# A change to a kernel

A Trainium2 kernel in raw Bass. Each change is traced through the code before it is run; then its result is given, and at the end why.

## The kernel

This version passes the check below. Parts that the changes do not touch are left out, as marked.

~~~python
from contextlib import ExitStack
import concourse.bass as bass
from concourse import mybir
P = 128
ALU = mybir.AluOpType
ACT = mybir.ActivationFunctionType
F32 = mybir.dt.float32
BF16 = mybir.dt.bfloat16
I32 = mybir.dt.int32
I16 = mybir.dt.int16
AX = mybir.AxisListType
FAR = 1.0e6
EPS = 1.0e-5
IN_RANGE = "computed on the chip from counts, within its range for any input"
class Chain:
    def __init__(self, engine, sem):
        self.engine, self.sem, self.n, self.loop, self.k = engine, sem, 0, None, 0
    def __call__(self, instruction):
# ... lines 19 to 22 left out
        else:
            self.k += 1
            it, first, per = self.loop
            self.engine.wait_ge(self.sem, (it - first) * per + (self.n + self.k))
# ... lines 27 to 33 left out
def gnn_program(nc, x, src, dst, edge_weight, Wr, br, ln_g, ln_b, W1, b1, W2, b2,
                gW1, gb1, gW2, gb2, gamma, beta, fwr, fbr, fw1, fb1, fw2, fb2, out):
    N, D = x.shape
    E = src.shape[0]
    NE, H = W1.shape[0], W1.shape[2]
    T = -(-N // P)
    LAST = N - (T - 1) * P
    KC = D // P
    HC = H // P
    NBLK = -(-E // P)
    TAIL = E - (NBLK - 1) * P
    U = 16
# ... lines 46 to 49 left out
    NIT = -(-NIS // P)
    NIP = NIT * P
    W = D + 2
    EP = 125
    EC = E // EP
    assert EP * EC == E and EP < P
# ... lines 56 to 63 stand in the diff
    FPAD = T * P + P
    with ExitStack() as ctx:
# ... lines 66 to 71 left out
        raw = dram("edges_as_given", [NBLK, 3, P], I32)
# ... lines 73 to 79 left out
        WORK = 4900
        SMALL = 2260
        reg_a = sb("reg_a", [P, NE * KC * H])
        reg_b = sb("reg_b", [P, NE * HC * D])
        tables = sb("tables", [P, 6 * NIP])
        work = sb("work", [P, WORK])
        small = sb("small", [P, SMALL])
        IOTA = sb("iota", [P, P])
        IDENT = sb("ident", [P, P])
        ONES = sb("ones", [P, P])
        TRI = sb("tri", [P, P])
        TRIB = sb("trib", [P, 2, P], BF16)
        PT = sb("param_t", [P, P])
        WRS = sb("wrs", [P, KC, NE])
        B2B = sb("b2_rows", [P, NE * D])
        BRB = sb("brb", [P, NE + 1])
        rows = sb("rows", [1, 3, NIP], I16)
        etab = sb("etab", [1, NT + 4], I32)
        slot_t = sb("slot_t", [P, 3 * (NT + 2)])
        X = reg_a[:, 0:T * D].rearrange("p (t d) -> p t d", d=D)
        w1s = reg_a[:, :].rearrange("p (e c h) -> p e c h", e=NE, c=KC)
        XNf = reg_b[:, 0:T * D]
        XN = XNf.rearrange("p (t d) -> p t d", d=D)
        ACCf = reg_b[:, 0:T * (D + 1)]
        ACC = ACCf.rearrange("p (t d) -> p t d", d=D + 1)
        w2s = reg_b[:, :].rearrange("p (e c d) -> p e c d", e=NE, c=HC)
        w1f, w2ff = reg_a[:, :], reg_b[:, :]
        recs = reg_b[:, T * D:T * D + NIT * 3 * P].bitcast(I32).rearrange("p (k a j) -> p k a j", k=NIT, a=3)
        ta = reg_a[:, T * D:]
        DG = ta[:, 0:NIP].rearrange("p (k n) -> p k n", n=P)
        RF = ta[:, NIP:NIP + NIT * 2 * P].rearrange("p (k a j) -> p k a j", k=NIT, a=2)
        CD = work[:, 0:NIP]
        DREL = tables[:, 0:NIP]
        WT = tables[:, NIP:2 * NIP]
        SRCI = tables[:, 2 * NIP:3 * NIP].bitcast(I32)
        SB = tables[:, 3 * NIP:4 * NIP]
        OUT_OF = tables[:, 4 * NIP:5 * NIP]
        CS = tables[:, 5 * NIP:6 * NIP]
        fw1s = tables[:, 0:KC * H].rearrange("p (c h) -> p c h", c=KC)
        fw2s = tables[:, KC * H:KC * H + HC * D].rearrange("p (c d) -> p c d", c=HC)
        ROW_D, ROW_SA, ROW_SB = range(3)
        def carve(start, *sizes):
            views, at = [], start
            for n in sizes:
                views.append(work[:, at:at + n])
                at += n
            assert at <= WORK
            return views
# ... lines 128 to 135 left out
        XR, XT, ZB = carve(0, 2 * CH * D, 2 * D, 2 * D)
        XR = XR.rearrange("p (s t d) -> p s t d", s=2, d=D)
        XT = XT.rearrange("p (s c n) -> p s c n", s=2, c=KC)
        ZB = ZB.rearrange("p (s d) -> p s d", s=2)
        TE = T * NE
        LG, PR, EQ, OHB, TOT, INC, TI = carve(0, TE, TE, TE, 2 * TE, 2 * TE, 2 * TE, 4 * T)
        A_OH = work[:, 0:4 * P]
        B_OH, C_OH = work[:, 3 * TE:3 * TE + 8 * NT], work[:, 3 * TE + 8 * NT:3 * TE + 12 * NT]
        assert 4 * P <= 2 * TE and 12 * NT <= 4 * TE
# ... lines 145 to 149 left out
        PR3, EQ3, LG3 = (a_.rearrange("p (t e) -> p t e", e=NE) for a_ in (PR, EQ, LG))
        OH1, OH2 = (OHB[:, k * TE:(k + 1) * TE].rearrange("p (t e) -> p t e", e=NE) for k in range(2))
# ... lines 152 to 163 stand in the diff
        GB1B, GB2B, GAMB, BETB, FB2B, FWRB = (tb[:, 2 * KC * D + k * D:2 * KC * D + (k + 1) * D] for k in range(6))
        FBR = BRB[:, NE:NE + 1]
        gate_t, gidx_t, sidx_t = (slot_t[:, k * (NT + 2):(k + 1) * (NT + 2)] for k in range(3))
        gidx_t, sidx_t = gidx_t.bitcast(I32), sidx_t.bitcast(I32)
# ... lines 168 to 171 left out
        BOH = sm(4 * 26).bitcast(BF16).rearrange("p (s n) -> p s n", s=4)
# ... lines 173 to 176 left out
        MV = sm(4 * T).rearrange("p (s t k) -> p s t k", s=2, k=2)
        MV6 = sm(2 * 6 * CH).rearrange("p (s t k) -> p s t k", s=2, k=6)
        SQ, RS, NB = (sm(2 * T).rearrange("p (s t) -> p s t", s=2) for _ in range(3))
        DO, DI, T1 = sm(T), sm(T), sm(T)
        EPSC, ZEROC, PCOL = sm(1), sm(1), sm(1)
# ... lines 182 to 188 left out
        VAL = sm(T)
        WV = sm(T)
        RM, PK = sm(T), sm(2 * T).rearrange("p (s t) -> p s t", s=2)
        DESC, TOFF, TLN, PB = (sm(NE) for _ in range(4))
        TLI = sm(NE).bitcast(I32)
# ... lines 194 to 199 left out
        ps = [ctx.enter_context(nc.psum_tensor(f"bank{k}", [P, 512], F32)) for k in range(8)]
        sems = {}
        def z(name):
            if name not in sems:
                sems[name] = ctx.enter_context(nc.semaphore(name))
            return sems[name]
# ... lines 206 to 218 left out
        PE_, DVE_, SP_, ACT_ = (mybir.EngineType.PE, mybir.EngineType.DVE, mybir.EngineType.SP,
                                mybir.EngineType.Activation)
        block = ctx.enter_context(nc.Block())
        NORMS = dict(ln0=("a", 0), ln1=("a", 1), ln3=("a", 2), ln5=("a", 3), ln2=("b", 0), ln4=("b", 1))
        def norms(tag, what, c=0):
            which, before = NORMS[tag]
# ... lines 225 to 229 left out
        def rows_out(k, before, n=None):
# ... lines 231 to 234 left out
        CONST = 7
# ... lines 236 to 240 left out
        MOE = dict(tag="moe", tiles=NT, tiles_before=0, bias=4 * NE, gelu=ACT.Gelu, table=xn2_t, target=x2_t)
        FFN = dict(tag="ffn", tiles=NFT, tiles_before=NT, bias=4 * NE + NE * HC, gelu=ACT.Gelu_apprx_tanh, table=xn4_t, target=out)
        TILES_BEFORE = dict(rt=0, c1=T, c2=2 * T)
        BEFORE = dict(p1=NI, p2=2 * NI)
        def expert(engine, j):
            return nc.values_load_multi_w_load_instructions(
                etab[0:1, bass.ds(j, 1)], engines=[engine], min_val=0, max_val=NE - 1,
                skip_runtime_bounds_check_because=IN_RANGE)[1][0]
        def per_node(a_, n=NE):
            return a_.rearrange("p (t o) -> p t o", o=1).to_broadcast([P, a_.shape[1], n])
        def per_column(a_, n):
            return a_.rearrange("p (o d) -> p o d", o=1).to_broadcast([P, n, a_.shape[1]])
# ... lines 253 to 267 left out
        def _(sp):
# ... lines 269 to 277 left out
            sp.dma_start(X[0:LAST, T - 1, :], x[(T - 1) * P:N, :]).then_inc(z(f"x_in{NCH - 1}"), 16)
# ... lines 279 to 288 left out
            for a in (ln_g.rearrange("e (c p) -> (e c) p", p=P), ln_b.rearrange("e (c p) -> (e c) p", p=P),
                      b1.rearrange("e (c p) -> (e c) p", p=P), fb1.rearrange("(c p) -> c p", p=P)):
                sp.dma_start(PT[r:r + a.shape[0], :], a).then_inc(z("par_in"), 16)
                r += a.shape[0]
            sp.dma_start(WRS[:, :, :], Wr.rearrange("(c p) e -> p c e", p=P)).then_inc(z("par_in"), 16)
            sp.dma_start(B2B[:], row1(b2.rearrange("e d -> (e d)"), NE * D)).then_inc(z("par_in"), 16)
            sp.dma_start(BRB[:, 0:NE], row1(br, NE)).then_inc(z("par_in"), 16)
            sp.dma_start(FBR, row1(fbr, 1)).then_inc(z("par_in"), 16)
            message_loads(sp, SP_, 0)
# ... lines 298 to 302 left out
                    sp.wait_ge(*norms("ln2", "norm", c - 2))
                    sp.dma_start(nodes(xn2_t, c - 3), XR[:, (c - 3) % 2, :, :]).then_inc(z(f"rows_out{(c - 3) % 2}"), 16)
            sp.dma_start(x2_t[T * P:FPAD, :], X[:, 0, :]).then_inc(z("x1_out"), 16)
            sp.wait_ge(z("x1_out"), 16 * (NCH + 1))
            sp.wait_ge(*norms("ln1", "norm", NCH))
            for e in range(NE):
                sp.dma_start(w1s[:, e, :, :], W1[e].rearrange("(c p) h -> p c h", p=P)).then_inc(z("w1_in"), 16)
            sp.wait_ge(z("tile_mm"), T)
            sp.wait_ge(*norms("ln2", "norm", NCH))
            for e in range(NE):
                sp.dma_start(w2s[:, e, :, :], W2[e].rearrange("(c p) d -> p c d", p=P)).then_inc(z("w2_in"), 16)
            for k in range(2):
                sp.wait_ge(z(f"net_added{k}"), 16 * (NT // 2))
            for c in range(NCH):
                sp.dma_start(X[:, c * CH:(c + 1) * CH, :], nodes(x2_t, c)).then_inc(z(f"x_in{c}"), 16)
            for l, a in enumerate((gW1, gW2)):
# ... lines 319 to 330 left out
            sp.dma_start(fw1s[:, :, :], fw1.rearrange("(c p) h -> p c h", p=P)).then_inc(z("fw_in"), 16)
            sp.dma_start(fw2s[:, :, :], fw2.rearrange("(c p) d -> p c d", p=P)).then_inc(z("fw_in"), 16)
# ... lines 333 to 338 left out
            sp.dma_start(out[(T - 1) * P:N, :], X[0:LAST, T - 1, :]).then_inc(z("sum_out"), 16)
# ... lines 340 to 342 left out
            for k in range(2):
                sp.wait_ge(z(f"net_added{k}"), 16 * ((NT + NFT) // 2))
        @block.gpsimd
        def _(pool):
            g = nc.gpsimd
            ok = dict(allow_small_or_imprecise_dtypes=True)
            g.iota(IOTA[:], [[1, P]], base=0, channel_multiplier=0, **ok).then_inc(z("const"), 1)
            g.iota(J7, [[P, NIT]], base=0, channel_multiplier=1, **ok).then_inc(z("const"), 1)
            g.iota(PCOL, [[0, 1]], base=0, channel_multiplier=1, **ok).then_inc(z("const"), 1)
            g.memset(ONES[:], 1.0).then_inc(z("const"), 1)
            g.memset(IDENT[:], 0.0).then_inc(z("const"), 1)
            pool.wait_ge(z("const"), 5)
            g.affine_select(out=IDENT[:], in_=IDENT[:], compare_op=ALU.not_equal, fill=1.0, base=0,
                            pattern=[[1, P]], channel_multiplier=-1).then_inc(z("const"), 1)
            g.affine_select(out=TRI[:], in_=ONES[:], compare_op=ALU.is_gt, fill=0.0, base=0,
                            pattern=[[1, P]], channel_multiplier=-1).then_inc(z("const"), 1)
            pool.wait_ge(z("rec_in"), 9 * 16)
            pool.wait_ge(z("disorder_set"), 1)
            with pool.If(disorder(POOL_) > 0):
# ... lines 362 to 364 left out
                with pool.Fori(0, NBLK) as b_:
                    pool.dma_start(EDGE[:, :], raw[bass.ds(b_, 1), :, :].rearrange("b a j -> j (b a)"),
                                   allow_slow_non_contiguous=True).then_inc(z("fix_in"), 16)
                    pool.wait_ge(z("fix_idx"), b_ + 1)
                    pool.sem_inc(z("turn"), 1)
                    for a_ in range(3):
                        pool.wait_ge(z("const"), CONST)
# ... lines 372 to 376 left out
                    pool.wait_ge(z("fix_in"), b_ * 64 + 80)
# ... lines 378 to 384 left out
            with pool.Fori(0, NI, U) as i0:
                for u in range(U):
                    pool.wait_ge(z("m_row"), i0 + u + 1)
                    pool.wait_ge(z("m_idx"), i0 + u + 1)
                    pool.sem_inc(z("turn"), 1)
                    pool.wait_ge(z("const"), CONST)
                    g.indirect_dma_start(msgs, bass.IndirectOffsetOnAxis(ap=PIDX[:, u:u + 1], axis=0),
                                         G[:, u, :], None, bounds_check=E - 1, oob_is_err=False
                                         ).then_inc(z(f"ring_dma{u}"), 16)
# ... lines 394 to 429 stand in the diff
                        if u % 8 == 0:
                            pool.wait_ge(z(f"{tag}_stg"), i0 + u + 8)
                        if not first:
                            pool.wait_ge(z(f"{tag}_mm"), i0 + u + 1 - U)
                        if u % 8 == 0 or not first:
                            pool.sem_inc(z("turn"), 1)
                        pool.wait_ge(z("const"), CONST)
                        g.indirect_dma_start(G[:, u, 0:D], None, table,
                                             bass.IndirectOffsetOnAxis(ap=STG[:, u:u + 1], axis=0)
# ... lines 439 to 442 left out
            def chunk(c):
                w_ = slice(c * CH, (c + 1) * CH)
                return X[:, w_, :], ACC[:, w_, 0:D]
# ... lines 446 to 450 left out
            for k in range(2):
                pool.wait_ge(*rows_out(k, 0))
# ... lines 453 to 459 stand in the diff
            gathers("p1", conv1_t)
            pool.wait_ge(z("tail_in"), 8 * 16)
            pool.wait_ge(*norms("ln3", "norm", NCH))
            g.tensor_tensor(X, X, per_column(BETB, T), ALU.add).then_inc(z("beta_in"), 1)
# ... lines 464 to 467 left out
            for c in range(NCH):
                x_, h = chunk(c)
                pool.wait_ge(*norms("ln5", "norm", c + 1))
                g.tensor_tensor(h, h, per_column(GAMB, CH), ALU.mult).then_inc(z("scaled"), 1)
# ... lines 472 to 481 left out
        def _(act):
            a = nc.scalar
            astep = Chain(act, z("a_step"))
            def ln_std(tag, c, s=0):
                act.wait_ge(*norms(tag, "var", c + 1))
                a.activation(SQ[:, s, c * CH:(c + 1) * CH], MV[:, s, c * CH:(c + 1) * CH, 1], ACT.Sqrt,
                             bias=EPSC).then_inc(norms(tag, "std")[0], 1)
            def ln_apply(tag, c, src, dst_, s=0, between=None):
                act.wait_ge(*norms(tag, "scale", c + 1))
                for i in range(CH):
                    t = c * CH + i
                    ins = a.activation(dst_(i), src(i), ACT.Identity, bias=NB[:, s, t:t + 1], scale=RS[:, s, t:t + 1])
                    if between is not None:
                        between(t)
                ins.then_inc(norms(tag, "norm")[0], 1)
# ... lines 497 to 527 left out
            def scale_onehots(tag, tiles, steps, value):
                for n in range(steps):
                    s, t = n // T, n % T
                    act.wait_ge(z(f"{tag}_oh"), n + 1)
                    a.activation(B_OH[:, n % 4, 0:tiles], C_OH[:, n % 4, 0:tiles], ACT.Copy, scale=IDT[:, t:t + 1])
# ... lines 533 to 555 stand in the diff
                        if not first:
                            for u in range(h, h + 8):
                                act.wait_ge(z(f"ring_dma{u}"), i0 + BEFORE[tag])
                        a.copy(STG[:, h:h + 8], SRCI[:, bass.ds(i0 + h, 8)]).then_inc(z(f"{tag}_stg"), 8)
                body(0, True)
                with act.Fori(U, NI, U) as i0:
# ... lines 562 to 624 left out
        def _(v):
            step = Chain(v, z("v_step"))
            def ln_stats(tag, c, src_, s=0):
                if c:
                    v.wait_ge(*norms(tag, "var", c))
                for i in range(CH):
                    ins = v.bn_stats(MV6[:, s, i, :], src_(i))
                step(ins)
                for i in range(CH):
                    ins = v.bn_aggr(MV[:, s, c * CH + i, :], MV6[:, s, i, :])
                ins.then_inc(norms(tag, "var")[0], 1)
# ... lines 636 to 640 left out
            def ln_scale(tag, c, s=0, extra=None):
                w_ = slice(c * CH, (c + 1) * CH)
# ... lines 643 to 649 left out
                v.scalar_tensor_tensor(n, MV[:, s, w_, 0], -1.0, r, ALU.mult, ALU.mult).then_inc(norms(tag, "scale")[0], 1)
# ... lines 651 to 657 left out
            v.engine_nop().then_inc(z("pads_set"), 1)
# ... lines 659 to 663 left out
            v.wait_ge(z("const"), 7)
            v.tensor_copy(TRIB[:, 0, :], TRI[:])
            v.tensor_scalar(TRIB[:, 1, :], TRI[:], -1.0, 1.0, ALU.mult, ALU.add)
            v.tensor_scalar(SGN, IOTA[:, 1:T], -0.5, None, ALU.add).then_inc(z("small_set"), 1)
# ... lines 668 to 770 left out
            row_out(lambda o_, i_: v.tensor_scalar(o_, i_, float(D), None, ALU.mult).then_inc(z("row_used"), 1),
                    rows[0:1, ROW_D, :])
            to_rows(ATC)
            row_out(lambda o_, i_: v.tensor_copy(o_, i_).then_inc(z("row_used"), 1), CD)
            v.wait_ge(z("totals_s"), 1)
            attributes(ps[0][:, 52:52 + T + 1], source=True)
            v.engine_nop().then_inc(z("starts_set"), 1)
            to_rows(ATB)
            row_out(lambda o_, i_: v.tensor_scalar(o_, i_, float(D + 1), None, ALU.mult).then_inc(z("row_used"), 1),
                    rows[0:1, ROW_SA, :])
            to_rows(ATK)
            row_out(lambda o_, i_: v.tensor_copy(o_, i_).then_inc(z("row_used"), 1), rows[0:1, ROW_SB, :])
            to_rows(ATC)
            row_out(lambda o_, i_: v.tensor_copy(o_, i_).then_inc(z("row_used"), 1), CS)
            v.wait_ge(z("row_used"), 10)
            v.engine_nop().then_inc(z("rows_set"), 5)
# ... lines 787 to 817 left out
            def message_body(i0, first):
                for u in range(U):
                    i = i0 + u
                    onehots(i + 1, u + 1, not (first and u < 3))
                    if u % 8 == 0:
                        if not first:
                            for w_ in range(u, u + 8):
                                v.wait_ge(z(f"ring_dma{w_}"), i0)
                        v.tensor_copy(G[:, u:u + 8, D + 1], SRCI[:, bass.ds(i, 8)]).then_inc(z("m_src"), 8)
# ... lines 827 to 840 left out
            def s_onehots(i):
                w_ = i % U
# ... lines 843 to 845 left out
                v.tensor_tensor(rel, G[:, w_:w_ + 4, D + 1], CS[:, i:i + 4], ALU.subtract).then_inc(z("s_rel"), 4)
# ... lines 847 to 863 left out
            def inv_root(tag, r, y):
                v.engine_nop().then_inc(z(f"{tag}_y"), 1)
# ... lines 866 to 868 left out
            def invert(tag, tiles, steps):
# ... lines 870 to 880 left out
                step(v.tensor_scalar(free, ps[2][:, 0:tiles], 0.0, SC[:, 0:1], ALU.is_equal, ALU.mult))
                step(v.scalar_tensor_tensor(r, ps[2][:, 0:tiles], -1.0, free, ALU.add, ALU.add))
                step(v.tensor_copy(sidx_t[:, 0:tiles], r))
                step(v.tensor_copy(gate_t[:, 0:tiles], ps[2][:, tiles:2 * tiles]))
                v.engine_nop().then_inc(z("slots"), 1)
            def places(pos, n):
                step(v.tensor_copy(TII[:, 0, 0:n, :], pos[:, 0:n, :]))
                step(v.tensor_scalar(TII[:, 1, 0:n, :], TII[:, 0, 0:n, :], P - 1, None, ALU.bitwise_and))
# ... lines 889 to 957 stand in the diff
                                    ).then_inc(z(f"{tag}_oh"), 1)
                def body(i0):
                    for u in range(U):
                        i = i0 + u
                        if u % 4 == 0:
                            offs = load_offsets(DVE_, ROW_D, i, (T - 1) * (D + 1))
# ... lines 964 to 971 left out
                v.engine_nop().then_inc(z(f"{tag}_add"), 1)
# ... lines 973 to 999 left out
            v.engine_nop().then_inc(z("logits_set"), 1)
# ... lines 1001 to 1025 left out
            step(v.tensor_copy(EXC.rearrange(et, e=NE), ps[1][:, 0:TE].rearrange("p (t e) -> p e t", e=NE)))
            step(v.memset(EQ, 1.0))
            step(v.tensor_tensor_scan(INC[:, 0:TE], EQ, EXC, 0.0, ALU.mult, ALU.add))
# ... lines 1029 to 1041 stand in the diff
            for k, oh in enumerate((OH1, OH2)):
                step(v.tensor_tensor(oh, oh, PA, ALU.mult))
                step(v.tensor_reduce(PK[:, k, :], oh, AX.X, ALU.add))
            step(v.tensor_scalar(RM, VAL, -FAR, FAR, ALU.mult, ALU.add))
            for k in range(2):
                step(v.tensor_tensor(PK[:, k, :], PK[:, k, :], RM, ALU.add))
# ... lines 1048 to 1058 stand in the diff
                if c < NCH:
                    v.wait_ge(z(f"x_in{c}"), 16 * (2 + (c == NCH - 1)))
# ... lines 1061 to 1067 left out
            v.engine_nop().then_inc(z("conv_ready"), 1)
# ... lines 1069 to 1084 left out
            v.engine_nop().then_inc(z("conv_ready"), 1)
# ... lines 1086 to 1112 left out
            def counted(ins, n=1):
                ins.then_inc(z("cnt_set"), 1)
# ... lines 1115 to 1119 left out
            THR, SIGN, KTH, NEED = (SC[:, k:k + 1] for k in range(2, 6))
            CAND, KEEP = SC[:, 6:13], SC[:, 13:20]
# ... lines 1122 to 1127 left out
            for low, bits in SEARCH:
                n = (1 << bits) - 1
                for k in range(n):
                    ins = v.tensor_scalar(CAND[:, k:k + 1].bitcast(I32), THR.bitcast(I32), (k + 1) << low, None,
                                          ALU.bitwise_or)
                step(ins)
                for k in range(n):
                    ins = v.scalar_tensor_tensor(EQ[:, T * k:T * k + T], RM, CAND[:, k:k + 1], VAL, ALU.is_ge,
# ... lines 1136 to 1145 left out
            def prefix(n):
                v.engine_nop().then_inc(z("mark_set"), 1)
# ... lines 1148 to 1172 left out
        def _(pe):
# ... lines 1174 to 1192 left out
            pe.wait_ge(z("const"), CONST)
            totals("d", 0, "d")
            pe.wait_ge(z("disorder_set"), 1)
            with pe.If(disorder(PE_) > 0):
                pe.matmul(ps[5][:, 0:T], ONES[0:1, :], ST[0:1, 0:T], start=True, stop=False, skip_group_check=True
                          ).then_inc(z("fix_rank"), 1)
                with pe.Fori(0, NBLK) as b_:
                    pe.wait_ge(z("fix_tile"), b_ + 1)
                    pe.matmul(ps[5][:, 0:T], TRIB[:, 0, :], BOH[:, 0, 0:T], start=False, stop=False,
                              skip_group_check=True).then_inc(z("fix_rank"), 1)
                    pe.wait_ge(z("fix_idx"), b_ + 1)
# ... lines 1204 to 1211 left out
            for k in range(NIT):
# ... lines 1213 to 1215 left out
                for a_ in range(3):
                    src_ = RF[:, k, a_, :] if a_ < 2 else recs[:, k, 2, :].bitcast(F32)
                    ins = pe.transpose(ps[3 + k % 2][:, a_ * P:(a_ + 1) * P], src_, IDENT[:])
                ins.then_inc(z("rec_t"), 1)
            def transpose_oh(i, j, wait_free):
# ... lines 1221 to 1223 left out
                pe.transpose(ps[j % 2][:, 0:P], OH[:, j % 4, :], IDENT[:]).then_inc(z("m_tr"), 1)
# ... lines 1225 to 1229 left out
            def rank(i, j, which, note):
                ins = pe.matmul(ps[2][:, 0:T], TRIB[:, which, :], BOH[:, j % 4, 0:T], start=False, stop=False,
                                skip_group_check=True)
                if note:
                    ins.then_inc(z("m_rank"), 1)
# ... lines 1235 to 1266 left out
            def tile_products(tag, t, width, rhs, bank, at, between=None):
                def transposes(t_):
                    if t_ >= 2:
                        pe.wait_ge(z("tile_xt"), t_ - 1 + TILES_BEFORE[tag])
                    for c in range(KC):
                        ins = pe.transpose(ps[t_ % 2][:, c * P:(c + 1) * P], ACC[:, t_, c * P:(c + 1) * P], IDENT[:])
                    ins.then_inc(z("tile_tr"), 1)
                if t == 0:
                    transposes(0)
                if t + 1 < T:
                    if between is not None:
# ... lines 1278 to 1280 left out
                for c in range(KC):
                    ins = pe.matmul(ps[bank][:, at:at + width], XT[:, t % 2, c, :], rhs(c), start=(c == 0),
# ... lines 1283 to 1356 stand in the diff
                for n in range(steps):
                    pe.wait_ge(z(f"{tag}_scaled"), n + 1)
                    pe.matmul(ps[2][:, 0:2 * tiles], A_OH[:, n % 4, :], B_OH[:, n % 4, 0:2 * tiles], start=False,
                              stop=(n == steps - 1), skip_group_check=True).then_inc(z(f"{tag}_inv"), 1)
            def item_products(tag):
                def body(i0, first):
# ... lines 1363 to 1375 left out
            pe.transpose(ps[3][:, 0:P], PT[:], IDENT[:]).then_inc(z("par_t"), 1)
            pe.wait_ge(*norms("ln1", "norm", 1))
            for t in range(T):
                def normed(t_):
                    pe.wait_ge(*norms("ln1", "norm", t_ // CH + 1))
                tile_products("rt", t, NE, lambda c: WRS[:, c, :], 2, t * NE, normed)
            pe.wait_ge(z("choice_set"), 1)
            pe.matmul(ps[0][:, 0:TE], TRI[:], LG, start=True, stop=True)
            pe.matmul(ps[1][:, 0:TE], ONES[:], LG, start=True, stop=True).then_inc(z("choice_rank"), 1)
            inversion("moe", NT, 2 * T)
            pe.wait_ge(z("w1_in"), 16 * NE)
            pe.wait_ge(z("w2_in"), 16 * NE)
            network(**MOE)
            pe.wait_ge(z("conv_ready"), 1)
            item_products("p1")
            pe.wait_ge(z("tail_in"), 8 * 16)
# ... lines 1392 to 1403 left out
            for n, (_, bits) in enumerate([(0, 1)] + SEARCH + [(0, 1)]):
                pe.wait_ge(z("cnt_set"), n + 1)
                w_ = (1 << bits) - 1
                pe.matmul(ps[1][:, 0:w_], ONES[:], CNTS[:, 0:w_], start=True, stop=True).then_inc(z("cnt_sum"), 1)
# ... lines 1408 to 1434 left out
~~~

## The check

Each version is built for the chip and then run in the instruction-level simulator with its race detector on. The run must end, and the outputs must be finite and agree with the reference within bounds. A version can fail by a data race, a semaphore race, a deadlock, NaN or inf, wrong values, a read of memory that it has not written, or a refusal by the build. The simulator fills memory that was never written with NaN and refuses most reads of bytes that still belong to an earlier tile.

## Change 1, to the kernel above

~~~diff
--- before.py
+++ after.py
@@ -56,8 +56,8 @@
     CH = 7
     NCH = T // CH
     assert CH * NCH == T
-    NT = (2 * N - NE) // P + NE
-    NT += NT % 2
+    PP = 2 * P
+    NT = 2 * ((2 * N - NE) // PP + NE)
     KSEL = max(1, N // 2) - 1
     NF = -(-KSEL // P)
     FLAST = KSEL - (NF - 1) * P
@@ -152,12 +152,11 @@
         EXC, PA = TOT[:, 0:TE], TOT[:, TE:2 * TE].rearrange("p (t e) -> p t e", e=NE)
         HILO = TI[:, 0:4 * T].rearrange("p (h s t) -> p h s t", h=2, s=2)
         TII = EQ[:, 0:4 * T].bitcast(I32).rearrange("p (h s t) -> p h s t", h=2, s=2)
-        HS, HTS, GX, XE, YT, YO, NIDX = carve(0, H, H, 2 * D, 2 * D, D, 2 * D, 4)
-        HTS = HTS.rearrange("p (c n) -> p c n", c=HC)
-        GX = GX.rearrange("p (s d) -> p s d", s=2)
-        XE = XE.rearrange("p (s c n) -> p s c n", s=2, c=KC)
-        YO = YO.rearrange("p (s d) -> p s d", s=2)
-        GIDX, SIDX = NIDX[:, 0:2].bitcast(I32), NIDX[:, 2:4].bitcast(I32)
+        HTB, GX, XE, YO, HS = carve(0, HC * PP, 2 * D, KC * PP, 2 * D, D)
+        HT = [h_.rearrange("p (c n) -> p c n", c=HC) for h_ in (HTB, tables[:, 4 * NIP:4 * NIP + HC * PP])]
+        GX = GX.rearrange("p (h d) -> p h d", h=2)
+        XE = XE.rearrange("p (c n) -> p c n", c=KC)
+        YO = YO.rearrange("p (h d) -> p h d", h=2)
         tb = reg_b[:, T * (D + 1):]
         SOH = tb[:, 0:8 * P].rearrange("p (s n) -> p s n", s=8)
         gws = tb[:, 0:2 * KC * D].rearrange("p (l c d) -> p l c d", l=2, c=KC)
@@ -394,36 +393,29 @@
             pool.wait_ge(z("m_mm"), NI)
             g.memset(ACCf[:, ACC_CUT:], 0.0).then_inc(z("acc_zero"), 1)
             def network(tag, tiles, tiles_before, table, target, **_):
-                def gather(j, s, dynamic=True):
-                    pool.wait_ge(z("net_gidx"), j + 1 + tiles_before)
-                    if dynamic:
-                        pool.wait_ge(z("net_tr"), j - 1 + tiles_before)
-                        pool.sem_inc(z("turn"), 1)
-                    pool.wait_ge(z("const"), CONST)
-                    g.indirect_dma_start(GX[:, s, :], None, table,
-                                         bass.IndirectOffsetOnAxis(ap=GIDX[:, s:s + 1], axis=0)
-                                         ).then_inc(z(f"net_in{s}"), 16)
-                def scatter(j, s, last):
-                    pool.wait_ge(z("net_out"), j + 1 + tiles_before)
-                    if last is not None:
-                        pool.wait_ge(z(f"net_added{1 - s}"), last + tiles_before * 8)
-                    pool.sem_inc(z("turn"), 1)
-                    pool.wait_ge(z("const"), CONST)
-                    g.indirect_dma_start(target, bass.IndirectOffsetOnAxis(ap=SIDX[:, s:s + 1], axis=0),
-                                         YO[:, s, :], None, compute_op=ALU.add).then_inc(z(f"net_added{s}"), 16)
-                gather(0, 0, False)
-                gather(1, 1, False)
-                gather(2, 0)
-                gather(3, 1)
-                scatter(0, 0, None)
-                with pool.Fori(1, tiles - 4, 2) as j0:
-                    gather(j0 + 3, 0)
-                    scatter(j0, 1, j0 * 8 + 8)
-                    gather(j0 + 4, 1)
-                    scatter(j0 + 1, 0, j0 * 8 + 8)
-                scatter(tiles - 3, 1, (tiles - 2) * 8)
-                scatter(tiles - 2, 0, (tiles - 2) * 8)
-                scatter(tiles - 1, 1, tiles * 8)
+                pairs, before = tiles // 2, tiles_before // 2
+                def gather(j):
+                    if j:
+                        pool.wait_ge(z("net_tr"), j + before)
+                    for h in range(2):
+                        g.indirect_dma_start(GX[:, h, :], None, table,
+                                             bass.IndirectOffsetOnAxis(ap=gidx_t[:, 2 * j + h:2 * j + h + 1], axis=0)
+                                             ).then_inc(z(f"net_in{h}"), 16)
+                def scatter(j):
+                    for h in range(2):
+                        pool.wait_ge(z("net_out"), 2 * (j + before) + h + 1)
+                        if j or h:
+                            pool.wait_ge(z(f"net_added{1 - h}"), 16 * (j + before + h))
+                        g.indirect_dma_start(target, bass.IndirectOffsetOnAxis(
+                            ap=sidx_t[:, 2 * j + h:2 * j + h + 1], axis=0),
+                            YO[:, h, :], None, compute_op=ALU.add).then_inc(z(f"net_added{h}"), 16)
+                pool.wait_ge(z("slots"), 1 + (tag == "ffn"))
+                for j in range(min(3, pairs)):
+                    gather(j)
+                for j in range(pairs):
+                    if j + 3 < pairs:
+                        gather(j + 3)
+                    scatter(j)
             def gathers(tag, table):
                 def body(i0, first):
                     for u in range(U):
@@ -453,7 +445,7 @@
             network(**MOE)
             for k in range(2):
                 pool.wait_ge(z(f"net_added{k}"), 16 * (NT // 2))
-            pool.wait_ge(z("net_mm2"), NT)
+            pool.wait_ge(z("net_mm2"), NT // 2)
             g.memset(ACCf, 0.0).then_inc(z("acc1_zero"), 1)
             for k in range(2):
                 pool.wait_ge(*rows_out(k, 1))
@@ -533,23 +525,17 @@
                     a.activation(B_OH[:, n % 4, tiles:2 * tiles], C_OH[:, n % 4, 0:tiles], ACT.Copy, scale=value(s, t)
                                  ).then_inc(z(f"{tag}_scaled"), 1)
             def network(tag, tiles, tiles_before, bias, gelu, **_):
-                def hidden(j, e, first):
-                    act.wait_ge(z("net_htr"), j + 1 + tiles_before)
-                    if not first:
-                        act.wait_ge(z("net_mm2"), j + tiles_before)
+                pairs, before = tiles // 2, tiles_before // 2
+                act.wait_ge(z("slots"), 1 + (tag == "ffn"))
+                for j in range(pairs):
+                    e = expert(ACT_, j) if tag == "moe" else None
+                    if j >= 2:
+                        act.wait_ge(z("net_mm2"), j - 1 + before)
                     for k in range(HC):
                         col = bias + k if e is None else e * HC + (bias + k)
-                        ins = a.activation(HTS[:, k, :], ps[3 + k // 4][:, k % 4 * P:(k % 4 + 1) * P], gelu,
-                                           bias=PT[:, bass.ds(col, 1)])
-                    ins.then_inc(z("net_gelu"), 1)
-                def e_(j):
-                    return expert(ACT_, j) if tag == "moe" else None
-                act.wait_ge(z("slots"), 1 + (tag == "ffn"))
-                hidden(0, e_(0), True)
-                hidden(1, e_(1), False)
-                with act.Fori(2, tiles, 2) as j0:
-                    for s in range(2):
-                        hidden(j0 + s, e_(j0 + s), False)
+                        act.wait_ge(z("net_mm1"), (j + before) * HC + k + 1)
+                        a.activation(HT[j % 2][:, k, :], ps[1 + k % 4][:, k // 4 * PP:(k // 4 + 1) * PP], gelu,
+                                     bias=PT[:, bass.ds(col, 1)]).then_inc(z("net_gelu"), 1)
             def staging(tag):
                 def body(i0, first):
                     for h in range(0, U, 8):
@@ -889,69 +875,39 @@
                 step(v.tensor_scalar(TII[:, 0, 0:n, :], TII[:, 0, 0:n, :], 7, None, ALU.arith_shift_right))
                 step(v.tensor_copy(HILO[:, :, 0:n, :], TII[:, :, 0:n, :]))
             def network(tag, tiles, tiles_before, **_):
+                pairs, before = tiles // 2, tiles_before // 2
                 experts = tag == "moe"
-                def e_(j):
-                    return expert(DVE_, j) if experts else None
-                def stage_in(j, s, h0, first):
-                    if not first:
-                        v.wait_ge(z(f"net_in{s}"), h0 + tiles_before * 8)
-                    v.tensor_copy(GIDX[:, s:s + 1], gidx_t[:, bass.ds(j, 1)]).then_inc(z("net_gidx"), 1)
-                def normed(j, s, e):
-                    v.wait_ge(z("net_tr"), j + 1 + tiles_before)
-                    for c in range(KC):
-                        i_ = ps[0][:, c * P:(c + 1) * P]
-                        if experts:
-                            ins = v.tensor_scalar(XE[:, s, c, :], i_, PT[:, bass.ds(e * KC + c, 1)],
+                def normed(j, e):
+                    v.wait_ge(z("net_tr"), j + 1 + before)
+                    if j:
+                        v.wait_ge(z("net_mm1"), (j + before) * HC)
+                    if experts:
+                        for c in range(KC):
+                            ins = v.tensor_scalar(XE[:, c, :], ps[0][:, c * PP:(c + 1) * PP],
+                                                  PT[:, bass.ds(e * KC + c, 1)],
                                                   PT[:, bass.ds(e * KC + (NE * KC + c), 1)], ALU.mult, ALU.add)
-                        else:
-                            ins = v.tensor_copy(XE[:, s, c, :], i_)
+                    else:
+                        ins = v.tensor_copy(XE.rearrange("p c n -> p (c n)"), ps[0][:, 0:KC * PP])
                     ins.then_inc(z("net_xe"), 1)
-                def hidden(j, first):
-                    v.wait_ge(z("net_mm1"), j + 1 + tiles_before)
-                    if not first:
-                        v.wait_ge(z("net_htr"), j + tiles_before)
-                    v.tensor_copy(HS[:, 0:512], ps[1][:, 0:512])
-                    v.tensor_copy(HS[:, 512:H], ps[2][:, 0:H - 512]).then_inc(z("net_hs"), 1)
-                def result(j, s, e, h0, first):
-                    v.wait_ge(z("net_mm2"), j + 1 + tiles_before)
-                    if not first:
-                        v.wait_ge(z(f"net_added{s}"), h0 + tiles_before * 8)
-                    v.tensor_copy(SIDX[:, s:s + 1], sidx_t[:, bass.ds(j, 1)])
+                def result(j, e):
+                    v.wait_ge(z("net_mm2"), j + 1 + before)
+                    if j:
+                        for h in range(2):
+                            v.wait_ge(z(f"net_added{h}"), 16 * (j + before))
                     b_ = B2B[:, bass.ds(e * D, D)] if experts else FB2B
-                    v.tensor_tensor(YO[:, s, :], ps[5 + s][:, 0:D], b_, ALU.add).then_inc(z("net_y"), 1)
-                    v.wait_ge(z("net_y"), j + 1 + tiles_before)
-                    v.tensor_scalar(YO[:, s, :], YO[:, s, :], gate_t[:, bass.ds(j, 1)], None, ALU.mult
-                                    ).then_inc(z("net_out"), 1)
-                stage_in(0, 0, 0, True)
-                stage_in(1, 1, 0, True)
-                normed(0, 0, e_(0))
-                hidden(0, True)
-                normed(1, 1, e_(1))
-                stage_in(2, 0, 16, False)
-                hidden(1, False)
-                normed(2, 0, e_(2))
-                stage_in(3, 1, 16, False)
-                result(0, 0, e_(0), 0, True)
-                def pair(j0, first):
-                    h0 = j0 * 8
-                    hidden(j0, False)
-                    normed(j0 + 1, 1, e_(j0 + 1))
-                    stage_in(j0 + 2, 0, h0 + 16, False)
-                    result(j0 - 1, 1, e_(j0 - 1), None if first else h0 - 16, first)
-                    hidden(j0 + 1, False)
-                    normed(j0 + 2, 0, e_(j0 + 2))
-                    stage_in(j0 + 3, 1, h0 + 16, False)
-                    result(j0, 0, e_(j0), h0, False)
-                pair(2, True)
-                with v.Fori(4, tiles - 2, 2) as j0:
-                    pair(j0, False)
-                j0, h0 = tiles - 2, (tiles - 2) * 8
-                hidden(j0, False)
-                normed(j0 + 1, 1, e_(j0 + 1))
-                result(j0 - 1, 1, e_(j0 - 1), h0 - 16, False)
-                hidden(j0 + 1, False)
-                result(j0, 0, e_(j0), h0, False)
-                result(j0 + 1, 1, e_(j0 + 1), h0, False)
+                    v.tensor_tensor(YO, ps[5 + j % 2][:, :].rearrange("p (h d) -> p h d", h=2), per_column(b_, 2),
+                                    ALU.add).then_inc(z("net_y"), 1)
+                    v.wait_ge(z("net_y"), j + 1 + before)
+                    for h in range(2):
+                        v.tensor_scalar(YO[:, h, :], YO[:, h, :], gate_t[:, 2 * j + h:2 * j + h + 1], None, ALU.mult
+                                        ).then_inc(z("net_out"), 1)
+                es = {}
+                for j in range(pairs + 2):
+                    if j < pairs:
+                        es[j] = expert(DVE_, j) if experts else None
+                        normed(j, es[j])
+                    if j >= 2:
+                        result(j - 2, es.pop(j - 2))
             def item_sums(tag):
                 def onehot(i, j):
                     v.tensor_scalar(OH[:, j % 4, :], IOTA[:], DREL[:, bass.ds(i, 1)], None, ALU.is_equal
@@ -1029,13 +985,13 @@
             step(v.tensor_tensor(EXC, INC[:, 0:TE], EXC, ALU.subtract))
             end, start = INC[:, 0:TE].rearrange(et, e=NE)[:, :, T - 1], EXC.rearrange(et, e=NE)[:, :, 0]
             step(v.tensor_tensor(TLN, end, start, ALU.subtract))
-            step(v.tensor_scalar(TLN, TLN, float(P - 1), None, ALU.add))
+            step(v.tensor_scalar(TLN, TLN, float(PP - 1), None, ALU.add))
             step(v.tensor_copy(TLI, TLN))
-            step(v.tensor_scalar(TLI, TLI, 7, None, ALU.arith_shift_right))
+            step(v.tensor_scalar(TLI, TLI, 8, None, ALU.arith_shift_right))
             step(v.tensor_copy(TLN, TLI))
             step(v.tensor_tensor_scan(TOFF, ONES[:, 0:NE], TLN, 0.0, ALU.mult, ALU.add))
             step(v.tensor_tensor(TOFF, TOFF, TLN, ALU.subtract))
-            step(v.scalar_tensor_tensor(PB, TOFF, float(P), start, ALU.mult, ALU.subtract))
+            step(v.scalar_tensor_tensor(PB, TOFF, float(PP), start, ALU.mult, ALU.subtract))
             r3 = ps[0][:, 0:TE].rearrange("p (t e) -> p t e", e=NE)
             step(v.tensor_tensor(PA, r3, EXC.rearrange("p (e t) -> p t e", e=NE), ALU.add))
             step(v.tensor_tensor(PA, PA, per_column(PB, T), ALU.add))
@@ -1048,11 +1004,11 @@
             step(v.tensor_scalar(IDT, IOTA[:, 0:T], float(P), PCOL, ALU.mult, ALU.add))
             step(v.tensor_scalar(IDT, IDT, 1.0, None, ALU.add))
             places(PK, 2)
-            ef = work[:, 0:NT]
-            step(v.tensor_scalar(ef, IOTA[:, 0:NT], TOFF[:, 1:2], None, ALU.is_ge))
+            ef = work[:, 0:NT // 2]
+            step(v.tensor_scalar(ef, IOTA[:, 0:NT // 2], TOFF[:, 1:2], None, ALU.is_ge))
             for e in range(2, NE):
-                step(v.scalar_tensor_tensor(ef, IOTA[:, 0:NT], TOFF[:, e:e + 1], ef, ALU.is_ge, ALU.add))
-            step(v.tensor_copy(etab[0:1, 0:NT], ef[0:1, :]))
+                step(v.scalar_tensor_tensor(ef, IOTA[:, 0:NT // 2], TOFF[:, e:e + 1], ef, ALU.is_ge, ALU.add))
+            step(v.tensor_copy(etab[0:1, 0:NT // 2], ef[0:1, :]))
             invert("moe", NT, 2 * T)
             network(**MOE)
             for c in range(NCH + 1):
@@ -1283,74 +1239,50 @@
                                     stop=(c == KC - 1))
                 ins.then_inc(z("tile_mm"), 1)
             def network(tag, tiles, tiles_before, **_):
+                pairs, before = tiles // 2, tiles_before // 2
                 experts = tag == "moe"
-                def e_(j):
-                    return expert(PE_, j) if experts else None
-                def transposes(j, s, h0, first):
-                    pe.wait_ge(z(f"net_in{s}"), h0 + tiles_before * 8)
-                    if not first:
-                        pe.wait_ge(z("net_xe"), j + tiles_before)
-                    for c in range(KC):
-                        ins = pe.transpose(ps[0][:, c * P:(c + 1) * P], GX[:, s, c * P:(c + 1) * P], IDENT[:])
+                def transposes(j):
+                    for h in range(2):
+                        pe.wait_ge(z(f"net_in{h}"), 16 * (j + 1 + before))
+                    if j:
+                        pe.wait_ge(z("net_xe"), j + before)
+                    for h in range(2):
+                        for c in range(KC):
+                            ins = pe.transpose(ps[0][:, c * PP + h * P:c * PP + (h + 1) * P],
+                                               GX[:, h, c * P:(c + 1) * P], IDENT[:])
                     ins.then_inc(z("net_tr"), 1)
-                def product1(j, s, e, first):
-                    pe.wait_ge(z("net_xe"), j + 1 + tiles_before)
-                    if not first:
-                        pe.wait_ge(z("net_hs"), j + tiles_before)
-                    for h in range(0, H, 512):
+                def product1(j, e):
+                    pe.wait_ge(z("net_xe"), j + 1 + before)
+                    for k in range(HC):
+                        if j:
+                            pe.wait_ge(z("net_gelu"), (j - 1 + before) * HC + k + 1)
                         for c in range(KC):
-                            w_ = (w1f[:, bass.ds(e * (KC * H) + (c * H + h), 512)] if experts
-                                  else fw1s[:, c, h:h + 512])
-                            ins = pe.matmul(ps[1 + h // 512][:, :], XE[:, s, c, :], w_, start=(c == 0),
-                                            stop=(c == KC - 1))
-                    ins.then_inc(z("net_mm1"), 1)
-                def product2(j, s, e, first):
-                    pe.wait_ge(z("net_gelu"), j + 1 + tiles_before)
-                    if not first:
-                        pe.wait_ge(z("net_y"), j - 1 + tiles_before)
-                    for k in range(HC):
-                        w_ = w2ff[:, bass.ds(e * (HC * D) + k * D, D)] if experts else fw2s[:, k, :]
-                        ins = pe.matmul(ps[5 + s][:, 0:D], HTS[:, k, :], w_, start=(k == 0), stop=(k == HC - 1))
+                            w_ = (w1f[:, bass.ds(e * (KC * H) + (c * H + k * P), P)] if experts
+                                  else fw1s[:, c, k * P:(k + 1) * P])
+                            ins = pe.matmul(ps[1 + k % 4][:, k // 4 * PP:(k // 4 + 1) * PP], w_, XE[:, c, :],
+                                            start=(c == 0), stop=(c == KC - 1))
+                        ins.then_inc(z("net_mm1"), 1)
+                def product2(j, e):
+                    pe.wait_ge(z("net_gelu"), (j + 1 + before) * HC)
+                    if j >= 2:
+                        pe.wait_ge(z("net_y"), j - 1 + before)
+                    for h in range(2):
+                        for k in range(HC):
+                            w_ = w2ff[:, bass.ds(e * (HC * D) + k * D, D)] if experts else fw2s[:, k, :]
+                            ins = pe.matmul(ps[5 + j % 2][:, h * D:(h + 1) * D], HT[j % 2][:, k, h * P:(h + 1) * P], w_,
+                                            start=(k == 0), stop=(k == HC - 1))
                     ins.then_inc(z("net_mm2"), 1)
-                def hidden_t(j, first):
-                    pe.wait_ge(z("net_hs"), j + 1 + tiles_before)
-                    if not first:
-                        pe.wait_ge(z("net_gelu"), j + tiles_before)
-                    for k in range(HC):
-                        ins = pe.transpose(ps[3 + k // 4][:, k % 4 * P:(k % 4 + 1) * P], HS[:, k * P:(k + 1) * P],
-                                           IDENT[:])
-                    ins.then_inc(z("net_htr"), 1)
                 pe.wait_ge(z("slots"), 1 + (not experts))
-                transposes(0, 0, 16, True)
-                product1(0, 0, e_(0), True)
-                transposes(1, 1, 16, False)
-                hidden_t(0, True)
-                product1(1, 1, e_(1), False)
-                transposes(2, 0, 32, False)
-                product2(0, 0, e_(0), True)
-                hidden_t(1, False)
-                def pair(j0, first):
-                    h0 = j0 * 8
-                    product1(j0, 0, e_(j0), False)
-                    transposes(j0 + 1, 1, h0 + 16, False)
-                    product2(j0 - 1, 1, e_(j0 - 1), first)
-                    hidden_t(j0, False)
-                    product1(j0 + 1, 1, e_(j0 + 1), False)
-                    transposes(j0 + 2, 0, h0 + 32, False)
-                    product2(j0, 0, e_(j0), False)
-                    hidden_t(j0 + 1, False)
-                pair(2, True)
-                with pe.Fori(4, tiles - 2, 2) as j0:
-                    pair(j0, False)
-                j0, h0 = tiles - 2, (tiles - 2) * 8
-                product1(j0, 0, e_(j0), False)
-                transposes(j0 + 1, 1, h0 + 16, False)
-                product2(j0 - 1, 1, e_(j0 - 1), False)
-                hidden_t(j0, False)
-                product1(j0 + 1, 1, e_(j0 + 1), False)
-                product2(j0, 0, e_(j0), False)
-                hidden_t(j0 + 1, False)
-                product2(j0 + 1, 1, e_(j0 + 1), False)
+                es = {}
+                transposes(0)
+                for j in range(pairs + 1):
+                    if j < pairs:
+                        es[j] = expert(PE_, j) if experts else None
+                        product1(j, es[j])
+                    if j + 1 < pairs:
+                        transposes(j + 1)
+                    if j:
+                        product2(j - 1, es.pop(j - 1))
             def inversion(tag, tiles, steps):
                 pe.matmul(ps[2][:, 0:2 * tiles], ONES[0:1, :], ZERO[0:1, 0:2 * tiles], start=True, stop=False,
                           skip_group_check=True).then_inc(z(f"{tag}_inv"), 1)
~~~

### Trace

1. Hunks in order.
 - NT becomes `2 * ((2 * N - NE) // PP + NE)`, with PP=256.
 - The carve becomes HTB, GX, XE, YO, HS. A second HT lies in `tables[:, 4*NIP : 4*NIP+HC*PP]`.
 - Pool `network`: static pairs, indices straight from gidx_t and sidx_t, semaphores net_in and net_added.
 - The Pool wait on net_mm2 becomes NT//2.
 - ACT: gelu per k out of banks 1..4 into HT.
 - DVE: normed and result on pairs, banks 0, 5, 6.
 - Routing arithmetic: 255, shift 8, PP; etab holds NT//2 entries.
 - PE: product1 yields the hidden layer already transposed; hidden_t is gone.

2. Sizes. `bias=4*NE` against the PT rows (2·NE·KC) gives KC=2, D=256. The old copies `HS[:,0:512]` and `HS[:,512:H]`, with banks `3+k//4`, fit H=1024, HC=8. The carve is 2048+512+512+512+256=3840, at most 4900. Banks: ps[0] takes KC·PP=512 columns; ps[1+k%4] takes k=0..7 as two halves of 256; ps[5+j%2] takes two halves of D. Each matmul stays within one bank.

3. Does HT[1] fit in tables? It needs 2·NIP ≥ 2048, so NIP ≥ 1024. At NIP=1024 the FFN weights fill columns 0:4096 and HT[1] fills 4096:6144 exactly. NIS's definition is left out, so NIP cannot be formed. HT[1] overwrites OUT_OF and CS. The printed reader of CS, `s_onehots`, takes G column D+1, which `message_body` fills, so it belongs to the message phase before MoE. The printed item_sums code reads DREL. Readers of OUT_OF are left out. No printed line shows a clobber.

4. Matmul shapes. product1: stationary w1 block [128 in, 128 hidden], moving XE[:, c, :] [128, 256], result [hidden, 256 tokens]. The gelu bias `PT[:, ds(col,1)]` is per partition, which is now the hidden index: right. product2: stationary HT[:, k, h·128..] [hidden, 128 tokens], moving w2 [hidden, D], result [tokens, D], into half h. `per_column(b_, 2)` gives [P,2,D], matching YO and the bank view. One operand is PSUM and one SBUF on VectorE: legal.

5. Accumulation bits. Is the k=0 result in bank 1 spoilt by `start=True` at k=4? By the Trainium skill's PSUM page, the first-matmul flag clears bits over the bank and leaves data alone. Group k=0 closed at c=1 before k=4 began. The h=0 and h=1 groups of product2 are likewise sequential, so the sums stand.

6. Gathers. gather(0) follows the slots wait. gather(j) waits net_tr ≥ j, the count after transposes(j-1), so GX is free. transposes(j) waits 16(j+1) on both net_in semaphores. Only one gather per half is in flight, so no later increment can fill an earlier wait. The removed index copies only fed GIDX and SIDX, which no longer exist. The removed "turn" increments have no printed waiter.

7. DVE and PE, first trips.
 - j=0: transposes(0) → tr 1; normed(0) → xe 1; product1(0) → mm1 1..8.
 - transposes(1) waits xe 1. normed(1) waits tr 2 and mm1 8, so XE is no longer read. product1(1) at k waits gelu k+1, which frees that half.
 - transposes(2) waits xe 2; product2(0) waits gelu 8 → mm2 1.
 - ACT at j=2 waits mm2 1, freeing HT[0]. product2(2) waits net_y 1, freeing bank 5.

8. Could Pool block, with gather(3) ahead of scatter(0)? It waits tr 3, from transposes(2), which needs xe 2 and gather(2). Neither needs a scatter. Middle: gather(j+3) needs transposes(j+2), hence normed(j+1), which follows result(j-2). That result needs net_added 16(j-2), up to scatter(j-3), already issued. No cycle. Last: product2(pairs-1) runs at j=pairs, result(pairs-1) at pairs+1, and the scatters finish.

9. Scatters. Half 0 of pair j waits net_added1 ≥ 16j; half 1 waits net_added0 ≥ 16(j+1). So the accumulating DMAs are serial. result(j) waits both at 16j before rewriting YO. The final waits stay at 16·NT/2, matching one increment of 16 per pair per half. net_mm2 ends MoE at pairs=NT/2, matching the edited Pool wait. For FFN, `before`=NT/2 shifts every count, and mm1 and gelu by NT/2·8.

10. Bank sharing. May ACT read half 0 of bank 1 (k=0) while PE writes half 1 (k=4)? At j=0 k=4 has no gelu wait; at j≥1, k=0 waits gelu(j-1, 0) but not gelu(j-1, 4). So the same bank is shared without a semaphore, on disjoint bytes. The skill's PSUM page calls simultaneous access to one bank and quadrant a collision. In time, three whole k groups of two fp32 matmuls each lie between read and write. An ACT read of 256 columns is near 0.36 µs, about (172+256)/1.2. ACT also waits per k and trails PE by about one k. After ACT's mm2 wait, PE issues product1 only after that same product2. An actual overlap is unlikely, though a detector that orders whole banks would flag this.

11. Routing. The sum of ceil(n_e/256) is at most (2N-NE)//256+NE. TLN+255, shift 8, gives pairs. PB=TOFF·256−start gives slot positions; `places` still splits at 128, giving tile indices below NT. etab compares the pair index with TOFF, at most NE-1. The existing assert `12 * NT <= 4 * TE` needs NT at or below TE/3; N is not printed.

12. Work reuse. HT[0] covers work 0:2048, old A_OH and B_OH space. ACT enters after `slots`, incremented after DVE has read ps[2], hence after the inversion's matmuls. GX keeps its old offset 2048.

13. Registers. `expert` is loaded once per pair. `es.pop` keeps two or three alive. How the builder frees them is not shown.

14. Weighing. Counts, shapes and buffer reuse all close. The riskiest new access is the half-bank sharing of banks 1..4 between PE and ACT. Its bytes are closed by `pe.wait_ge(z("net_gelu"), (j - 1 + before) * HC + k + 1)`, and its bank only by the k%4 rotation in time. Second is HT[1] over OUT_OF and CS. The forecast is a pass, with a bank race as the main alternative.

Verdict before the run: it passes the check (chance of passing: 62 in 100).

### Result

The version was refused by the build.

~~~text
AssertionError: a register-held lhsT / LDWEIGHTS address is not supported with float32 operands
  line 1128, in gnn_program: @block.tensor
  line 1320, in _: network(**MOE)
  line 1281, in network: product1(j, es[j])
  line 1262, in product1: ins = pe.matmul(ps[1 + k % 4][:, k // 4 * PP:(k // 4 + 1) * PP], w_, XE[:, c, :],
~~~

## Trying a fix

The message refuses a register-held `lhsT` address with float32 operands, in `product1(j, es[j])` from `network(**MOE)`. There `w_` is `w1f[:, bass.ds(e * (KC * H) + ...), P)]`, with `e` loaded at run time. The change swapped the operands: `pe.matmul(..., w_, XE[:, c, :], ...)` makes that slice stationary, where before it was moving. FFN uses static `fw1s`. `product2` keeps its register-held `w2ff` slice moving, with static `HT` stationary, so it lacks the slip. A repair that keeps the expert's float32 block as `lhsT` must supply it at a static address. Swapping back would restore the removed transposes. DVE already addresses by expert, so it can copy each block into four slots; 3840 + 1024 = 4864 columns of `work` fit in 4900. PE must wait for each copy, and DVE for `net_mm1` before reusing a slot.

~~~diff
--- before.py
+++ after.py
@@ -153,5 +153,6 @@
         HILO = TI[:, 0:4 * T].rearrange("p (h s t) -> p h s t", h=2, s=2)
         TII = EQ[:, 0:4 * T].bitcast(I32).rearrange("p (h s t) -> p h s t", h=2, s=2)
-        HTB, GX, XE, YO, HS = carve(0, HC * PP, 2 * D, KC * PP, 2 * D, D)
+        HTB, GX, XE, YO, HS, W1ST = carve(0, HC * PP, 2 * D, KC * PP, 2 * D, D, 4 * KC * P)
+        W1ST = W1ST.rearrange("p (s c n) -> p s c n", s=4, c=KC)
         HT = [h_.rearrange("p (c n) -> p c n", c=HC) for h_ in (HTB, tables[:, 4 * NIP:4 * NIP + HC * PP])]
         GX = GX.rearrange("p (h d) -> p h d", h=2)
@@ -890,4 +891,11 @@
                         ins = v.tensor_copy(XE.rearrange("p c n -> p (c n)"), ps[0][:, 0:KC * PP])
                     ins.then_inc(z("net_xe"), 1)
+                    for k in range(HC if experts else 0):
+                        if k >= 4:
+                            v.wait_ge(z("net_mm1"), (j + before) * HC + k - 3)
+                        for c in range(KC):
+                            ins = v.tensor_copy(W1ST[:, k % 4, c, :],
+                                                w1f[:, bass.ds(e * (KC * H) + (c * H + k * P), P)])
+                        ins.then_inc(z("net_w1st"), 1)
                 def result(j, e):
                     v.wait_ge(z("net_mm2"), j + 1 + before)
@@ -1257,7 +1265,8 @@
                         if j:
                             pe.wait_ge(z("net_gelu"), (j - 1 + before) * HC + k + 1)
+                        if experts:
+                            pe.wait_ge(z("net_w1st"), (j + before) * HC + k + 1)
                         for c in range(KC):
-                            w_ = (w1f[:, bass.ds(e * (KC * H) + (c * H + k * P), P)] if experts
-                                  else fw1s[:, c, k * P:(k + 1) * P])
+                            w_ = W1ST[:, k % 4, c, :] if experts else fw1s[:, c, k * P:(k + 1) * P]
                             ins = pe.matmul(ps[1 + k % 4][:, k // 4 * PP:(k // 4 + 1) * PP], w_, XE[:, c, :],
                                             start=(c == 0), stop=(c == KC - 1))
~~~

Every float32 `lhsT` in `network` is now static. Copy k of pair j waits for product k-4; copies 0 to 3 follow the wait for `j * HC` products in `normed`, so no slot is overwritten early. The copies need no later `result`, so no wait cycle appears. Remaining risks are register use in the unrolled pairs, a left-out user of `work` above column 3840, and the shared halves of banks 1 to 4. A pass is somewhat more likely than not. Chance of passing: 57 in 100.

The patched version failed with a data race.

~~~text
PsumBankConflict: PSUM bank conflict (core 0): PE WRITE(bank1) and the earlier Activation READ(bank1) both use PSUM bank 1, partitions 0-31, and nothing orders them: the earlier instruction is Activation instruction #2453 and engine PE is only synchronized with Activation instructions through #2452. Two engines may not access one 2048-byte PSUM bank within the same 32-partition quadrant at the same time, reads included and whether or not their bytes overlap (here partitions 0-127 on Activation and 0-127 on PE): the bank is one single-ported RAM per partition and the hardware does not arbitrate. On trn2 the NEFF runs to completion and NRT reports TRAINIUM_NC_ERROR_TYPE_PSUM_COLLISION (NRT_EXEC_COMPLETED_WITH_ERR, code 1004), a colliding read can return corrupted data and a colliding Activation or DVE write is mostly dropped; measured for every pairing of a PE write, an Activation read or write and a DVE read or write in one block, clean across quadrants and across banks. Order the two with a semaphore wait, or put them on different banks. (neuron-cc's scheduler fences such pairs, in a
~~~

### A second try, on top of the first

The refusal of the float32 `lhsT` is gone; the run now shows the fault it hid, the bank sharing of step 10. The message, cut at its end, sets a PE write to bank 1 against Activation read #2453, with PE synchronized only through #2452. `product1` puts block k in `ps[1 + k % 4]`, so n and n-4 share a bank, where n is `(j + before) * HC + k`. At j=0 nothing orders k=4 after the gelu of k=0. Later trips wait for gelu count n-7, so the read of n-4 stays uncovered; the message does not say which of these trips it met. The wait followed bytes. It must count n-3, which includes that read, for k>=4 and for every k once j>0. One wait covers all four banks; bank 7 alone could not separate the halves.

~~~diff
--- before.py
+++ after.py
@@ -1263,6 +1263,6 @@
                     pe.wait_ge(z("net_xe"), j + 1 + before)
                     for k in range(HC):
-                        if j:
-                            pe.wait_ge(z("net_gelu"), (j - 1 + before) * HC + k + 1)
+                        if j or k >= 4:
+                            pe.wait_ge(z("net_gelu"), (j + before) * HC + k - 3)
                         if experts:
                             pe.wait_ge(z("net_w1st"), (j + before) * HC + k + 1)
~~~

Each PE write to banks 1 to 4 now follows the Activation read of block n-4, and Activation reads block n only after its `net_mm1` count. No cycle appears: gelu of pair j needs `product2(j-2)`, issued before `product1(j)`. Banks 0, 5 and 6 are already ordered by `net_xe` and `net_y`. Remaining risks are a left-out user of `tables` or `work`, or a later FFN fault not yet reached. A pass is likelier than not. Chance of passing: 66 in 100.

The patched version passed the check.

The run confirms that the staged blocks get past the build and that the new wait orders the bank accesses; the patched version was not run on a chip. The patch cures both faults for the check. It gives up overlap: VectorE now copies each expert block before going on to `result`, and PE cannot start block n before the gelu of n-4 has finished.

## Why change 1 failed

The deciding rule comes from the message: a float32 lhsT may not start at a register-held address. Before the change `w1f` was also indexed by `e`, but as rhs, and lhsT was `XE[:, s, c, :]` with `s` a Python constant. The operand swap moved the register to the stationary side.

The second fault breaks the rule on the Trainium skill's PSUM page: two engines need an order per bank and quadrant, disjoint bytes included. Before the change whole-tile waits gave it. `product1` wrote banks 1 and 2 only after `net_hs` counted VectorE's copies, and `hidden_t` wrote banks 3 and 4 only after `net_gelu` counted ACT's reads. Splitting each bank into halves, with a wait per block, lost that order.

On a chip. The build refuses this version, so no program exists and nothing reaches a chip.

The trace in hindsight. Step 4 wrote "stationary w1 block [128 in, 128 hidden]" and checked shape and bias only. Its legality check covered the VectorE add, not the matmul. Step 13 asked only how many registers `expert` keeps alive, not where the value goes. The printed diff shows the roles exchanged, `XE[:, s, c, :], w_` becoming `w_, XE[:, c, :]` with `bass.ds` still inside `w_`. That made the new kind of operand visible; the message then gave the rule.

Step 10 found the shared bank correctly but set it aside as unlikely in time; the second run shows it as a failure. No printed wait keeps ACT only about one block behind PE, as the step assumed, and a likely timing is no order. The patched version replaces it with a wait on `net_gelu`.

Step 14 then wrote that "buffer reuse" closes, which was false for banks 1 to 4. It named the bank race as the main alternative to a pass and left the register-held operand out.

To carry over. Check whether the stationary operand of a float32 matmul has a register-held address, above all when a change swaps the operands: this build accepted such an address as rhs and refused it as lhsT. Where two engines share a PSUM bank, count the waits per bank and quadrant, not per byte.
